# A change to a kernel

A Trainium2 kernel in raw Bass. Each change is traced through the code before it is run; then its result is given, and at the end why.

## The inputs

From the reference program:

~~~python
kernel_name = 'mk_vit_tower_d1_tok_img4096_r4_70a930'
~~~

The reference program's inputs, by name, type and shape:

~~~text
x: float32 [16, 128, 64, 2]
L0_tok_log_dt: float32 [128]
L0_tok_B: float32 [128, 64, 2]
L0_tok_inv_A_real: float32 [128, 64]
L0_tok_A_imag: float32 [128, 64]
L0_attn_Wq: float32 [1024, 1024]
L0_attn_bq: float32 [1024]
L0_attn_Wk: float32 [1024, 1024]
L0_attn_bk: float32 [1024]
L0_attn_Wv: float32 [1024, 1024]
L0_attn_bv: float32 [1024]
L0_attn_Wo: float32 [1024, 1024]
L0_attn_bo: float32 [1024]
L0_ffn_gate_q: int32 [2752, 1024]
L0_ffn_gate_scale: float32 [2752]
L0_ffn_gate_A: float32 [1024, 32]
L0_ffn_gate_B: float32 [32, 2752]
L0_ffn_up_q: int32 [2752, 1024]
L0_ffn_up_scale: float32 [2752]
L0_ffn_up_A: float32 [1024, 32]
L0_ffn_up_B: float32 [32, 2752]
L0_ffn_down_q: int32 [1024, 2752]
L0_ffn_down_scale: float32 [1024]
L0_ffn_down_A: float32 [2752, 32]
L0_ffn_down_B: float32 [32, 1024]
~~~

## The kernel

This version passes the check below. Parts that the changes do not touch are left out, as marked.

~~~python
import math
from contextlib import ExitStack
import concourse.bass as bass
from concourse import mybir
F32 = mybir.dt.float32
F32R = mybir.dt.float32r
F16 = mybir.dt.float16
BF16 = mybir.dt.bfloat16
I32 = mybir.dt.int32
ALU = mybir.AluOpType
ACT = mybir.ActivationFunctionType
X = mybir.AxisListType.X
P = 128
C, H, N = 16, 128, 64
# ... lines 15 to 19 left out
EPS = 1e-5
def bc(ap, n, at):
    shape = list(ap.shape)
    shape.insert(at, n)
    return ap.unsqueeze(at).broadcast_to(shape)
def start_free(nc, sems, count):
    for sem in sems:
        nc.sync.sem_inc(sem, count)
def apart(eng, passed, *waits):
    for sem, value in waits:
        eng.wait_ge(sem, value)
    eng.sem_inc(passed, 1)
class Chain:
    def __init__(self, eng, sem):
        self.eng, self.sem, self.count, self.turn = eng, sem, 0, 0
    def loop(self, it, n):
        self.turn = it * n
    def end(self, turns, n, first):
        assert self.count - first == n, (self.count - first, n)
        self.count, self.turn = first + turns * n, 0
    def mark(self, ins):
        self.count += 1
        ins.then_inc(self.sem, 1)
        return self.count
    def now(self):
        return self.turn + self.count
    def wait(self):
        self.eng.wait_ge(self.sem, self.now())
    def after(self, ins):
        self.mark(ins)
        self.wait()
UH = 8
UNITS = H // UH
CUT = 3
TI, TJ = 8, 16
TAB = 2 * TI + TJ
STEPS_OF = [P * k for k in range(TI)] + [TJ * k for k in range(TI)] + list(range(TJ))
HALF_H = H // 2
LEAD_H = 2 * UH
def ssm_and_norm(nc, ssm, cr, ci, h0_dram, xn_hi, xn_lo, ident, w_first, wv_first, b_first, first, rooms):
    sems = []
    with ExitStack() as st:
        sb = rooms.filler("v2", "small")
        def sem(name):
            sems.append(nc.alloc_semaphore(name))
            return sems[-1]
        two = range(2)
        par = sb("ssm_par", [P, 5, H])
        cre, cim = sb("c_re", [P, H, C]), sb("c_im", [P, H, C])
        t01 = sb("ssm_t01", [P, 2, H])
        t = [t01[:, 0, :], t01[:, 1, :]] + [sb(f"ssm_t{k}", [P, H]) for k in range(2, 12)]
        nrm0 = sb("n_nrm0", [P, D])
        er, ek, ew = (nrm0[:, 2 * H * k:2 * H * (k + 1)].rearrange("p (a h) -> p a h", a=2) for k in range(3))
        steps = sb("table_steps", [P, TAB])
        half = [sb(f"half{k}", [P, 1]) for k in range(7)]
        phase, mag = sb("phase", [P, H, TAB]), sb("magnitude", [P, H, TAB])
        tab1 = first.w[:].rearrange("p a b c n -> p (a b c n)").bitcast(F32).rearrange("p (h k) -> p h k", k=TAB)
        tab2 = first.wv[:].rearrange("p a b n -> p (a b n)").bitcast(F32).rearrange("p (h k) -> p h k", k=TAB)
        a1, a2, at = (sb(n, [P, H, TI]) for n in ("a1", "a2", "a_tmp"))
        series, taylor, inverse_square = sb("series", [P, 2, H]), sb("taylor", [P, 6, 2]), sb("inverse_square", [P, H])
        phase_room = phase[:].rearrange("p h k -> p (h k)").rearrange("p (s n) -> p s n", n=UH * P)
        mag_room = mag[:].rearrange("p h k -> p (h k)").rearrange("p (s n) -> p s n", n=UH * P)
        w = [[phase_room[:, 2 * s + k, :] for k in two] for s in two]
        v = [mag_room[:, s, :] for s in two]
        xt = [sb(f"n_xt{s}", [P, KT * C, UH]) for s in two]
        tok = [sb(f"n_tok{s}", [P, D]) for s in two]
        nrm = [nrm0[:], mag_room[:, 3, :]]
        total, square, minus_mean, std = ([sb(f"n_{n}{s}", [P, 1]) for s in two] for n in ("total", "square", "mean", "std"))
        rs = [sb(f"n_rs{s}", [P, 2]) for s in two]
        eps = sb("n_eps", [P, 1])
        with ExitStack() as tables_only:
            phase_ps = [tables_only.enter_context(nc.psum_tensor(f"phase_ps{k}", [P, HALF_H, TAB], F32)) for k in two]
        ps = [st.enter_context(nc.psum_tensor(f"ssm_ps{s}", [P, UH // 2, P], F32)) for s in two]
        v_second = st.enter_context(nc.psum_tensor("v_second", [P, UH // 2 * P], F32))
        cuts_room = st.enter_context(nc.psum_tensor("cuts", [P, 4, UH * P // 8], F32))
        cuts = cuts_room[:, 0:2, :].rearrange("p s (h k) -> p s h k", k=TI)
        ab_ps = cuts_room[:, 2, :].rearrange("p (k h) -> p k h", k=2)
        at_ps = cuts_room[:, 3, :].rearrange("p (h k) -> p h k", k=TI)
        pt = st.enter_context(nc.psum_tensor("n_pt", [P, KT, P], F32))
        pn = st.enter_context(nc.psum_tensor("n_pn", [P, KT, P], F32))
# ... lines 100 to 106 stand in the diff
        logdt, inva, aim, br, bi = (par[:, k, :] for k in range(5))
        nc.all_engine_barrier()
        block = st.enter_context(nc.Block())
        def four(room, n):
            return room.rearrange("p (h a b) -> p h a b", h=UH, b=n)
        def channels(u, start=0, end=UH):
            return slice(u * UH + start, u * UH + end)
        def heads(k):
            return slice(k * HALF_H, (k + 1) * HALF_H)
        by_dve = range(UNITS - 3, UNITS)
        def normalised(eng, u):
            if u in by_dve:
                eng.wait_ge(s_nrd, u - by_dve[0] + 1)
            elif u >= 0:
                eng.wait_ge(s_nrm, u + 1)
        def ready(u):
            return 1 + u * UH // LEAD_H if u < UNITS // 2 else HALF_H // LEAD_H + 1
        def leads(g):
            return slice(g * LEAD_H, (g + 1) * LEAD_H)
        def each(lag, k):
            return 0 <= k - lag < UNITS
        @block.sync
        def _(sp):
            sp.dma_start(first.bias[:], b_first).then_inc(first.s_bias, 16)
            sp.dma_start(par[:], ssm).then_inc(s_in, 16)
            sp.dma_start(cre[:], cr).then_inc(s_c, 16)
            sp.dma_start(cim[:], ci).then_inc(s_c, 16)
            sp.dma_start(first.raw_v[:], wv_first).then_inc(first.s_raw_v, 16)
            sp.dma_start(first.raw[:], w_first).then_inc(first.s_raw, 16)
            for u in range(UNITS):
                sp.wait_ge(s_tok, u + 1)
                sp.dma_start(h0_dram[:, channels(u), :], tok[u % 2][:]).then_inc(s_out[u % 2], 16)
                if u == UNITS - 7:
                    first.exchange(sp, 0)
            for s in two:
                sp.wait_ge(s_out[s], 8 * UNITS)
        @block.gpsimd
        def _(pool):
            for at_, count, step in ((0, TI, P), (TI, TI, TJ), (2 * TI, TJ, 1)):
                nc.gpsimd.iota(steps[:, at_:at_ + count], [[step, count]], base=0, channel_multiplier=0,
                               allow_small_or_imprecise_dtypes=True).then_inc(s_const, 1)
            chain = Chain(pool, s_pool)
            tt, ts = nc.gpsimd.tensor_tensor, nc.gpsimd.tensor_scalar
            for k in range(1, 7):
                chain.mark(nc.gpsimd.memset(taylor[:, k - 1, 0:1], (-1) ** k / math.factorial(2 * k + 1)))
                chain.mark(nc.gpsimd.memset(taylor[:, k - 1, 1:2], (-1) ** k / math.factorial(2 * k)))
            pool.wait_ge(s_in, 16)
            pool.wait_ge(s_im, 1)
            y, y2, sin, cos = t[6], t[8], series[:, 0, :], series[:, 1, :]
            chain.after(ts(y2[:], t[3][:], MAGIC, None, ALU.add))
            chain.after(ts(y2[:], y2[:], MAGIC, None, ALU.subtract))
            chain.after(tt(y[:], t[3][:], y2[:], ALU.subtract))
            chain.after(ts(y[:], y[:], math.pi, None, ALU.mult))
            chain.after(tt(y2[:], y[:], y[:], ALU.mult))
            chain.after(tt(series[:], bc(y2[:], 2, 1), bc(taylor[:, 5, :], H, 2), ALU.mult))
            for k in range(4, -1, -1):
                chain.after(tt(series[:], series[:], bc(taylor[:, k, :], H, 2), ALU.add))
                chain.after(tt(series[:], series[:], bc(y2[:], 2, 1), ALU.mult))
            chain.after(ts(series[:], series[:], 1.0, None, ALU.add))
            chain.after(tt(sin, sin, y[:], ALU.mult))
            chain.mark(tt(y[:], sin, cos, ALU.mult))
            chain.after(tt(t[7][:], sin, sin, ALU.mult))
            pool.wait_ge(s_expm, 2)
            chain.mark(ts(y[:], y[:], 2.0, None, ALU.mult))
            chain.mark(ts(t[7][:], t[7][:], -2.0, None, ALU.mult))
            chain.after(ts(t[8][:], t[4][:], 1.0, None, ALU.add))
            chain.mark(tt(t[8][:], t[8][:], t[5][:], ALU.mult))
            chain.mark(tt(t[6][:], y[:], t[4][:], ALU.mult))
            chain.after(tt(t[7][:], t[7][:], t[4][:], ALU.mult))
            chain.after(tt(t[7][:], t[7][:], t[8][:], ALU.add))
            chain.mark(tt(t[8][:], br, t[7][:], ALU.mult))
            chain.mark(tt(t[9][:], bi, t[6][:], ALU.mult))
            chain.mark(tt(t[10][:], br, t[6][:], ALU.mult))
            chain.after(tt(t[11][:], bi, t[7][:], ALU.mult))
            chain.mark(tt(t[8][:], t[8][:], t[9][:], ALU.subtract))
            chain.after(tt(t[10][:], t[10][:], t[11][:], ALU.add))
            chain.mark(tt(t[6][:], t[8][:], t[1][:], ALU.mult))
            chain.mark(tt(t[7][:], t[10][:], aim, ALU.mult))
            chain.mark(tt(t[9][:], t[8][:], aim, ALU.mult))
            chain.after(tt(t[11][:], t[10][:], t[1][:], ALU.mult))
# ... lines 187 to 198 stand in the diff
                if part == 1:
                    chain.after(tt(at[:, hs, :], bc(b[:, hs], TI, 2), tab2[:, hs, 0:TI], ALU.mult))
                if part == 2:
                    tt(a1[:, hs, :], a1[:, hs, :], at[:, hs, :], ALU.add).then_inc(s_a1, 1)
            def second_rotation(hs, part):
                if part == 0:
                    pool.wait_ge(s_a1, ready(UNITS - 1))
                    chain.mark(tt(a2[:, hs, :], bc(b[:, hs], TI, 2), tab1[:, hs, 0:TI], ALU.mult))
                if part == 1:
                    chain.after(tt(at[:, hs, :], bc(a[:, hs], TI, 2), tab2[:, hs, 0:TI], ALU.mult))
                if part == 2:
                    tt(a2[:, hs, :], a2[:, hs, :], at[:, hs, :], ALU.subtract).then_inc(s_a2, 1)
            for u in range(UNITS):
                s, ch, cut = u % 2, channels(u), channels(u, 0, CUT)
                pool.wait_ge(s_tab, 2 if u < UNITS // 2 else 5)
                if u >= 2:
                    pool.wait_ge(s_mm, 2 * (u - 1))
                nc.gpsimd.tensor_tensor(four(v[s], TJ), bc(tab1[:, ch, TI:2 * TI], TJ, 3), bc(tab1[:, ch, 2 * TI:TAB], TI, 2),
                                        ALU.mult).then_inc(s_v1, 1)
                pool.wait_ge(s_a1, ready(u))
                nc.gpsimd.tensor_tensor(four(w[s][0], C), bc(a1[:, ch, :], C, 3), bc(cre[:, ch, :], KT, 2), ALU.mult)
# ... lines 220 to 225 stand in the diff
                if 3 <= u < UNITS // 2:
                    pool.wait_ge(s_tab, 5)
                if 3 <= u < 6:
                    first_rotation(heads(1), u - 3)
                if u in (6, 7):
                    for part in ((0,) if u == 6 else (1, 2)):
                        second_rotation(heads(1), part)
            pool.wait_ge(s_v, UNITS)
            pool.wait_ge(first.s_scale_v, 1)
            for part in two:
                cols = slice(part * KT * VW // 2, (part + 1) * KT * VW // 2)
                nc.gpsimd.tensor_scalar(first.wv[:, 0, 0, cols], first.raw_v[:, cols], first.scale_v[:], None,
                                        ALU.mult).then_inc(first.s_hi_v, 1)
        @block.tensor
        def _(pe):
            def product(u, part):
                s = u % 2
                pe.wait_ge(s_v, 2 * u + part + 1)
                if part == 0:
                    pe.wait_ge(s_wp, u + 1)
                    pe.wait_ge(s_wd, u + 1)
                if u:
                    pe.wait_ge(s_ev[part], u)
                for h in range(UH // 2):
                    cols = slice((part * UH // 2 + h) * P, (part * UH // 2 + h + 1) * P)
                    for k in two:
                        last = nc.tensor.matmul(ps[part][:, h, :], v[s][:, cols], w[s][k][:, cols], start=(k == 0), stop=(k == 1))
                last.then_inc(s_mm, 1)
            def to_tokens(u):
                for part in two:
                    pe.wait_ge(s_ev[part], u + 1)
                if u:
                    pe.wait_ge(s_tok, u)
                else:
                    pe.wait_ge(s_tab, 3)
                for i in range(KT):
                    last = nc.tensor.transpose(pt[:, i, :], xt[u % 2][:, i * C:(i + 1) * C, :].rearrange("p c h -> p (c h)"), ident[:])
                last.then_inc(s_tr, 1)
            def to_features(u):
                normalised(pe, u)
                if u:
                    pe.wait_ge(s_lo, u)
                for i in range(KT):
                    last = nc.tensor.transpose(pn[:, i, :], nrm[u % 2][:, i * P:(i + 1) * P], ident[:])
                    if i + 1 == KT or (u + 1 == UNITS and i + 1 == KT // 2):
                        last.then_inc(s_trn, 1)
            for k in range(UNITS + 2):
                if each(0, k):
                    product(k, 0)
                if each(1, k):
                    to_tokens(k - 1)
                if each(0, k):
                    product(k, 1)
                if each(2, k):
                    to_features(k - 2)
        @block.scalar
        def _(act):
            act.wait_ge(s_re, 1)
            nc.scalar.activation(t[4][:], t[2][:], ACT.Exp).then_inc(s_expm, 1)
            nc.scalar.activation(t[5][:], t[2][:], ACT.Tanh, scale=0.5).then_inc(s_expm, 1)
            for k, step in enumerate(STEPS_OF):
                last = nc.scalar.activation(mag[:, :, k], t[2][:], ACT.Exp, scale=float(step))
            last.then_inc(s_mag, 1)
            act.wait_ge(s_im, 1)
            act.wait_ge(s_taken, 1)
            for k, step in enumerate(STEPS_OF):
                last = nc.scalar.activation(phase_ps[1][:, :, k], t[3][:, heads(1)], ACT.Copy, scale=float(step))
            last.then_inc(s_angle, 1)
            act.wait_ge(s_const, 3 + 15)
            i, j1, j0 = slice(0, TI), slice(TI, 2 * TI), slice(2 * TI, TAB)
            quarter = half[5]
# ... lines 297 to 302 stand in the diff
                nc.scalar.activation(phase_ps[k][:, :, i], phase_ps[k][:, :, i], ACT.Sin, scale=TWO_PI)
                nc.scalar.activation(phase_ps[k][:, :, j1], phase_ps[k][:, :, j1], ACT.Sin, scale=half[1][:])
                nc.scalar.activation(phase_ps[k][0:N, :, j0], phase_ps[k][0:N, :, j0], ACT.Sin, scale=TWO_PI)
                act.wait_ge(s_cos, k + 1)
                nc.scalar.activation(phase_ps[k][N:P, :, j0], tab2[N:P, hs, j0], ACT.Sin, scale=-TWO_PI, bias=quarter[N:P, :]).then_inc(s_trig, 1)
            nc.scalar.activation(std[0][:], eps[:], ACT.Sqrt).then_inc(s_ready, 1)
            act.wait_ge(s_ready, 1)
            def columns(u, part):
                act.wait_ge(s_mm, 2 * u + part + 1)
                if u >= 2:
                    act.wait_ge(s_tr, u - 1)
                nc.scalar.activation(xt[u % 2][:, :, part * UH // 2:(part + 1) * UH // 2], ps[part][:].rearrange("p h m -> p m h"),
                                     ACT.Copy).then_inc(s_ev[part], 1)
            def tokens(u):
                act.wait_ge(s_tr, u + 1)
                if u >= 2:
                    act.wait_ge(s_out[u % 2], 16 * (u // 2))
                    act.wait_ge(s_mean, u - 1)
                    normalised(act, u - 2)
                nc.scalar.activation(tok[u % 2][:].rearrange("p (i j) -> p i j", j=P), pt[:], ACT.Identity,
                                     accum_out=total[u % 2][:]).then_inc(s_tok, 1)
            def squares(u):
                act.wait_ge(s_mean, u + 1)
                act.wait_ge(s_tab, 5)
                if u >= 2:
                    act.wait_ge(s_trn, u - 1)
                nc.scalar.activation(nrm[u % 2], tok[u % 2][:], ACT.Square, bias=minus_mean[u % 2][:],
                                     accum_out=square[u % 2][:]).then_inc(s_sq, 1)
            def deviation(u):
                act.wait_ge(s_sq, u + 1)
                nc.scalar.activation(std[u % 2][:], square[u % 2][:], ACT.Sqrt, scale=1.0 / D, bias=eps[:]).then_inc(s_std, 1)
            def normalise(u):
                act.wait_ge(s_rs, u + 1)
                act.wait_ge(s_turn, u + 1)
                nc.scalar.activation(nrm[u % 2], tok[u % 2][:], ACT.Identity, scale=rs[u % 2][:, 0:1], bias=rs[u % 2][:, 1:2]).then_inc(s_nrm, 1)
            def high(u, tiles=slice(0, KT), done=0):
                act.wait_ge(s_trn, u + 1 + done)
                nc.scalar.activation(xn_hi[:, tiles, :].rearrange("p k (c h) -> p k c h", h=H)[:, :, :, channels(u)],
                                     pn[:, tiles, :].rearrange("p k (c h) -> p k c h", h=UH), ACT.Copy).then_inc(s_hi, 1)
            for k in range(UNITS + 3):
                if k == UNITS:
                    tokens(k - 1)
                if each(3, k):
                    if k - 3 < UNITS - 1:
                        high(k - 3)
                    else:
                        for part in two:
                            high(k - 3, slice(part * KT // 2, (part + 1) * KT // 2), part)
                if each(2, k) and k - 2 not in by_dve:
                    normalise(k - 2)
                if each(0, k):
                    columns(k, 0)
                if each(1, k) and k < UNITS:
                    tokens(k - 1)
                if each(0, k):
                    columns(k, 1)
                if each(1, k):
                    squares(k - 1)
                    deviation(k - 1)
        @block.vector
        def _(dve):
            chain = Chain(dve, s_dve)
            tt, ts, stt = nc.vector.tensor_tensor, nc.vector.tensor_scalar, nc.vector.scalar_tensor_tensor
            nc.vector.memset(eps[:], EPS).then_inc(s_const, 1)
            for k, (above, below) in enumerate(((-1.0, 1.0), (-TWO_PI, TWO_PI), (TWO_PI, -TWO_PI), (math.pi / 2, 0.0),
                                                (0.0, math.pi / 2), (math.pi / 2, math.pi / 2), (1.0, -1.0))):
                nc.vector.memset(half[k][0:N, :], above).then_inc(s_const, 1)
                nc.vector.memset(half[k][N:P, :], below).then_inc(s_const, 1)
            first.find_tops(nc, dve, chain)
            dve.wait_ge(s_in, 16)
            chain.after(ts(er, par[:, 0:2, :], -87.0, 88.0, ALU.max, ALU.min))
            chain.after(ts(ek, er, 1.0 / math.log(2.0), None, ALU.mult))
            chain.after(ts(ek, ek, MAGIC, MAGIC, ALU.add, ALU.subtract))
            chain.mark(ts(ew.bitcast(I32), ek, 127.0, 2.0 ** 23, ALU.add, ALU.mult))
            chain.after(stt(er, ek, -0.693359375, er, ALU.mult, ALU.add))
            chain.after(stt(er, ek, 2.12194440e-4, er, ALU.mult, ALU.add))
            chain.after(ts(ek, er, 1 / math.factorial(7), None, ALU.mult))
            for k in range(6, 0, -1):
                chain.after(stt(ek, ek, 1 / math.factorial(k), er, ALU.add, ALU.mult))
            chain.after(stt(t01[:], ek, 1.0, ew, ALU.add, ALU.mult))
            chain.after(tt(t[2][:], t[1][:], t[0][:], ALU.mult))
            ts(t[2][:], t[2][:], -1.0, None, ALU.mult).then_inc(s_re, 1)
            chain.after(tt(t[3][:], aim, t[0][:], ALU.mult))
            turns = phase_ps[1][:].rearrange("p h k -> p (h k)")[:, 0:H]
            chain.mark(ts(turns, t[3][:], 1.0 / (2 * math.pi), None, ALU.mult))
            chain.wait()
            ts(t[3][:], t[3][:], 1.0 / (2 * math.pi), None, ALU.mult).then_inc(s_im, 1)
            dve.wait_ge(s_im, 1)
            dve.wait_ge(s_const, 3 + 15)
            pair, j0 = slice(0, 2 * TI), slice(2 * TI, TAB)
            def phases(k):
                hs, turn = heads(k), phase_ps[k]
                if k == 0:
                    tt(turn[:], bc(turns[:, hs], TAB, 2), bc(steps[:], HALF_H, 1), ALU.mult).then_inc(s_taken, 1)
                    dve.wait_ge(s_taken, 1)
# ... lines 398 to 403 stand in the diff
                ts(tab2[N:P, hs, j0].bitcast(I32), turn[N:P, :, j0].bitcast(I32), 0x7FFFFFFF, None, ALU.bitwise_and).then_inc(s_phase, 1)
            phases(0)
            chain.mark(tt(inverse_square[:], t[1][:], t[1][:], ALU.mult))
            chain.after(tt(nrm0[:, 0:H], aim, aim, ALU.mult))
            chain.after(tt(inverse_square[:], inverse_square[:], nrm0[:, 0:H], ALU.add))
# ... lines 409 to 415 stand in the diff
                if part == 0:
                    tt(tab2[:, hs, :], phase_ps[k][:], mag[:, hs, :], ALU.mult).then_inc(s_tab, 1)
                elif part == 1:
                    tt(tab1[:, hs, :], tab1[:, hs, :], mag[:, hs, :], ALU.mult).then_inc(s_tab, 1)
                else:
                    hs = slice(HALF_H + (part - 2) * HALF_H // 2, HALF_H + (part - 1) * HALF_H // 2)
                    tt(tab1[:, hs, :], tab1[:, hs, :], mag[:, hs, :], ALU.mult).then_inc(s_tab, 1)
            def first_rotation(g):
                hs = leads(g)
                chain.mark(tt(a1[:, hs, :], bc(ab_ps[:, 0, hs], TI, 2), tab1[:, hs, 0:TI], ALU.mult))
                chain.after(tt(at_ps[:], bc(ab_ps[:, 1, hs], TI, 2), tab2[:, hs, 0:TI], ALU.mult))
                tt(a1[:, hs, :], a1[:, hs, :], at_ps[:], ALU.add).then_inc(s_a1, 1)
            def second_rotation(g):
                hs = leads(g)
                chain.mark(tt(a2[:, hs, :], bc(ab_ps[:, 1, hs], TI, 2), tab1[:, hs, 0:TI], ALU.mult))
                if g == 0:
                    dve.wait_ge(s_a1, 1)
                else:
                    dve.wait_ge(s_a2, g)
                chain.after(tt(at_ps[:], bc(ab_ps[:, 0, hs], TI, 2), tab2[:, hs, 0:TI], ALU.mult))
                tt(a2[:, hs, :], a2[:, hs, :], at_ps[:], ALU.subtract).then_inc(s_a2, 1)
            dve.wait_ge(s_mag, 1)
# ... lines 438 to 446 stand in the diff
            def slices(u):
                s, ch, hs = u % 2, channels(u), channels(u, CUT, UH)
                dve.wait_ge(s_a2, ready(u))
                if u >= 2:
                    dve.wait_ge(s_v, 2 * (u - 1))
                    dve.wait_ge(s_wd, u - 1)
                ts(cuts[:, s, 0:UH, :], tab2[:, ch, TI:2 * TI], 1.0, None, ALU.mult).then_inc(s_cut, 1)
                ts(cuts[:, s, UH + CUT:2 * UH, :], a2[:, hs, :], 1.0, None, ALU.mult).then_inc(s_cut, 1)
            def second_factor(u):
                s, hs = u % 2, channels(u, CUT, UH)
                dve.wait_ge(s_cut, 2 * (u + 1))
                if u >= 2:
                    dve.wait_ge(s_mm, 2 * (u - 1))
                tt(four(w[s][1], C)[:, CUT:UH], bc(cuts[:, s, UH + CUT:2 * UH, :], C, 3), bc(cim[:, hs, :], KT, 2),
                   ALU.mult).then_inc(s_wd, 1)
            def second_power(u, part):
                mine = slice(part * UH // 2, (part + 1) * UH // 2)
                ch = channels(u, part * UH // 2, (part + 1) * UH // 2)
                if u or part:
                    dve.wait_ge(s_v, 2 * u + part)
                return chain.mark(tt(v_second[:].rearrange("p (h a b) -> p h a b", h=UH // 2, b=TJ), bc(cuts[:, u % 2, mine, :], TJ, 3),
                                     bc(tab2[:, ch, 2 * TI:TAB], TI, 2), ALU.mult))
            def power(u, part, made):
                cols = slice(part * UH // 2 * P, (part + 1) * UH // 2 * P)
                dve.wait_ge(s_v1, u + 1)
                dve.wait_ge(s_dve, made)
                tt(v[u % 2][:, cols], v[u % 2][:, cols], v_second[:], ALU.add).then_inc(s_v, 1)
            def mean(u):
                dve.wait_ge(s_tok, u + 1)
                normalised(dve, u - 2)
                ts(minus_mean[u % 2][:], total[u % 2][:], -1.0 / D, None, ALU.mult).then_inc(s_mean, 1)
            def inverse(u):
                dve.wait_ge(s_std, u + 1)
                normalised(dve, u - 2)
                nc.vector.reciprocal(rs[u % 2][:, 0:1], std[u % 2][:]).then_inc(s_rs, 1)
                if u not in by_dve:
                    dve.wait_ge(s_rs, u + 1)
                    tt(rs[u % 2][:, 1:2], minus_mean[u % 2][:], rs[u % 2][:, 0:1], ALU.mult).then_inc(s_turn, 1)
            def normalise(u):
                dve.wait_ge(s_rs, u + 1)
                ts(nrm[u % 2], tok[u % 2][:], minus_mean[u % 2][:], rs[u % 2][:, 0:1], ALU.add, ALU.mult).then_inc(s_nrd, 1)
            def low(u, tiles=slice(0, KT), done=0):
                dve.wait_ge(s_hi, u + 1 + done)
                tt(xn_lo[:, tiles, :].rearrange("p k (c h) -> p k c h", h=H)[:, :, :, channels(u)],
                   pn[:, tiles, :].rearrange("p k (c h) -> p k c h", h=UH),
                   xn_hi[:, tiles, :].rearrange("p k (c h) -> p k c h", h=H)[:, :, :, channels(u)], ALU.subtract).then_inc(s_lo, 1)
            slices(0)
            for k in range(-1, UNITS + 3):
                if k == 1:
                    mean(0)
                if each(-1, k):
                    second_factor(k + 1)
                    made = second_power(k + 1, 0)
                if each(2, k):
                    inverse(k - 2)
                    if k - 2 in by_dve:
                        normalise(k - 2)
                if each(-1, k):
                    power(k + 1, 0, made)
                if k == UNITS:
                    mean(k - 1)
                if each(3, k):
                    if k - 3 < UNITS - 1:
                        low(k - 3)
                    else:
                        first.low(nc, dve, 0, 1)
                        for part in two:
                            low(k - 3, slice(part * KT // 2, (part + 1) * KT // 2), part)
                if each(-1, k):
                    made = second_power(k + 1, 1)
                if each(-2, k) and k not in (0, 2, 4):
                    slices(k + 2)
                if 7 <= k < 11:
                    first.find_big_quarter(nc, dve, chain, 0, k - 7)
                if k == UNITS - 3:
                    first.find_scale(nc, dve, chain, 0)
                if each(-1, k):
                    power(k + 1, 1, made)
                if k in (0, 2, 4):
                    second_rotation(k // 2 + 1)
# ... lines 527 to 536 left out
CH = 512
# ... lines 538 to 549 left out
R = 32
I = 2752
# ... lines 552 to 554 left out
HB = FULL * 2 * P + P
Q_ZERO, Q_STEP, LR_SCALE = 7.5, 0.005, 0.02
PAIRS = NCH // 2
BPP = C // PAIRS
# ... lines 559 to 585 left out
READ = Events(("gate_a", "up_a", "gate_b", "up_b"), ("gate_a", "up_a", "gate_b", "up_b"),
              ("w1", "v", "w3", "x5", "w2", "gate_a", "x7", "gate_b", "up_a"))
# ... lines 588 to 612 left out
class First:
    def __init__(self, nc, rooms, small):
# ... lines 615 to 622 left out
        self.s_bias, self.s_raw, self.s_raw_v, self.s_big_v, self.s_put_v, self.s_all_v, self.s_scale_v, self.s_hi_v, self.s_lo_v = (
            nc.alloc_semaphore("w_" + n)
# ... lines 625 to 665 left out
def power_of_two(chain, low, scale, top, least=1e-20):
# ... lines 667 to 673 left out
def layer(nc, t, out, first, rooms, small, xn_hi, xn_lo, ident, mask, h0_dram):
    def put(name, shape, dt, room, skip=0):
        return rooms.put(name, shape, dt, room, skip)
    sem = nc.alloc_semaphore
# ... lines 678 to 692 left out
    hid_dram = nc.dram_tensor("hidden_parts", (C, P, HB), F16, kind="Internal").ap()
# ... lines 694 to 759 left out
    with ExitStack() as st:
        st.enter_context(nc.psum_tensor("acc_room", [P, 4, CH], F32))
        ps_l = st.enter_context(nc.psum_tensor("ps_l", [P, 2, CH], F32))
    with ExitStack() as st:
        st.enter_context(nc.psum_tensor("acc_and_low_room", [P, 5, CH], F32))
        f2_room = st.enter_context(nc.psum_tensor("hid_f2", [P, 3 * CH], F32))
        f2 = f2_room[:, 0:KD * P].rearrange("p (k t) -> p k t", t=P)
    s_big, s_put, s_all, s_scale, s_whi, s_wlo = (sem("c_" + n) for n in ("big", "put", "all", "scale", "whi", "wlo"))
    s_proj, s_hi, s_lo, s_score, s_tr, s_pth, s_ptl, s_val, s_ox, s_ol, s_dve = (
        sem("c_" + n) for n in ("proj", "hi", "lo", "score", "tr", "pth", "ptl", "val", "ox", "ol", "dve"))
    s_mask, s_max, s_sub, s_exp, s_rc, s_prob = (
        [sem(f"c_{n}{p}") for p in two] for n in ("mask", "max", "sub", "exp", "rc", "prob"))
    s_od, s_pool = [sem(f"c_od{s}") for s in two], sem("c_pool")
    s_job, s_stat, s_square, s_lim_put, s_lim, s_wscale, s_wraw, s_woh, s_wol = (
        sem("d_" + n) for n in ("job", "stat", "square", "lim_put", "lim", "wscale", "wraw", "woh", "wol"))
    s_o = [sem(f"d_o{s}") for s in range(3)]
    s_h0, s_h1out = ([sem(f"d_{n}{s}") for s in two] for n in ("h0", "h1out"))
    s_bob, s_res, s_acc, s_h1, s_mv, s_std, s_nrm, s_trn, s_xhi, s_xlo, s_lr, s_lowh, s_lowl = (
        sem("d_" + n) for n in ("bob", "res", "acc", "h1", "mv", "std", "nrm", "trn", "xhi", "xlo", "lr", "lowh", "lowl"))
    s_araw, s_norm, s_ups, s_ahi, s_alo, s_braw, s_bhi, s_blo, s_scl, s_scaled, s_adraw, s_adhi, s_adlo = (
        sem("g_" + n) for n in ("araw", "norm", "ups", "ahi", "alo", "braw", "bhi", "blo", "scl", "scaled", "adraw", "adhi", "adlo"))
    s_lst = [sem(f"g_lst{c}") for c in range(NCH)]
    s_qraw, s_q, s_qsum, s_lraw, s_lev = (sem("g_" + n) for n in ("qraw", "q", "qsum", "lraw", "lev"))
    s_prod, s_low, s_term, s_first, s_read, s_silu, s_hid, s_hhi, s_hlo, s_inner = (
        sem("g_" + n) for n in ("prod", "low", "term", "first", "read", "silu", "hid", "hhi", "hlo", "inner"))
    s_e1, s_e2, s_e3, s_e4 = (sem(f"g_sum{n}") for n in (1, 2, 3, 4))
    s_t1h, s_t2h, s_t3h, s_t4h, s_t1l, s_t2l, s_t3l, s_t4l = (sem(f"g_t{n}{part}") for part in ("hi", "lo") for n in (1, 2, 3, 4))
    s_out = [sem(f"g_out{k}") for k in two]
    s_bdraw, s_bd, s_iact, s_ist = (sem("f_" + n) for n in ("bdraw", "bd", "iact", "ist"))
    s_parts = [sem(f"f_parts{k}") for k in four]
    s_dprod, s_dread, s_dfirst, s_half = (sem("f_" + n) for n in ("dprod", "dread", "dfirst", "half"))
    s_f1, s_f2, s_f3, s_f4 = (sem(f"f_f{n}") for n in (1, 2, 3, 4))
    s_dh = [sem(f"f_sum_hi{n}") for n in (1, 2, 3, 4)]
    s_dl = [sem(f"f_sum_lo{n}") for n in (1, 2, 3, 4)]
    s_l1, s_l2, s_l3, s_l4 = (sem(f"f_level_sum{n}") for n in (1, 2, 3, 4))
    s_h1d, s_yout = sem("f_h1d"), [sem(f"f_yout{s}") for s in two]
    s_dscl, s_dscl2, s_main, s_dlr, s_lrt, s_sum, s_y1, s_y = (
        sem("f_" + n) for n in ("dscl", "dscl2", "main", "dlr", "lrt", "sum", "y1", "y"))
# ... lines 798 to 836 left out
    def _(sp):
# ... lines 838 to 854 left out
        def load_job(q):
# ... lines 856 to 861 left out
            if q == 1:
                sp.wait_ge(s_square, 1)
# ... lines 864 to 925 left out
        def spread_low(c):
            sp.wait_ge(s_lowh, 2 * c + 2)
            sp.wait_ge(s_lowl, 2 * c + 2)
            for s in two:
                for m in two:
                    for group in four:
                        src = (lowh, lowl)[group // 2][64 * s + R * m:64 * s + R * m + R, 2 * c:2 * c + 2, :]
                        dst = lst[R * group:R * group + R, m, c * CH:(c + 1) * CH].rearrange("p (v s t) -> p v s t", s=2, t=H)[:, :, s, :]
                        sp.dma_start(dst, src).then_inc(s_lst[c], 16)
# ... lines 935 to 973 left out
        for g, (i, p) in enumerate(JOBS):
# ... lines 975 to 995 left out
            rows = slice(p * BPP, (p + 1) * BPP)
            if i < FULL:
                dst = hid_dram[rows, :, i * 2 * P:(i + 1) * 2 * P].rearrange("n p f -> p n f")
                src = hid[g % 2][:].rearrange("p n a t -> p n (a t)")
            else:
                dst = hid_dram[rows, :, i * 2 * P:HB].rearrange("n p f -> p n f")
                src = hid[g % 2][:, :, 0, :]
            sp.dma_start(dst, src).then_inc(s_out[g % 2], 16)
# ... lines 1004 to 1057 left out
        chain = Chain(pool, s_pool)
        tt = nc.gpsimd.tensor_tensor
# ... lines 1060 to 1584 left out
    def _(act):
# ... lines 1586 to 1617 left out
        def squares():
            act.wait_ge(s_job, 32)
            nc.scalar.activation(raw_v[0:2 * R, 0:D], raw_v[0:2 * R, 0:D], ACT.Square, accum_out=stat[0:2 * R, 0:1]).then_inc(s_square, 1)
# ... lines 1621 to 1748 left out
        def gate(g, c):
            act.wait_ge(s_read, READ(g, ("gate_a", "gate_b")[c]))
            rows = rows_of(g)
            nc.scalar.activation(gs[g % 2][c][rows, :], gs[g % 2][c][rows, :], ACT.Silu).then_inc(s_silu, 1)
        def high_hidden(g, c):
# ... lines 1754 to 1757 left out
            rows = rows_of(g)
            nc.scalar.activation(hid_at(g, c)[0][rows, :, :], us[g % 2][c][rows, :].rearrange("p (n t) -> p n t", t=H), ACT.Copy).then_inc(s_hhi, 1)
# ... lines 1760 to 1874 left out
    def _(dve):
        chain = Chain(dve, s_dve)
        tt, ts, stt = nc.vector.tensor_tensor, nc.vector.tensor_scalar, nc.vector.scalar_tensor_tensor
# ... lines 1878 to 2142 left out
        def hidden(g, c):
            rows = rows_of(g)
            dve.wait_ge(s_silu, 2 * g + 1 + c)
            dve.wait_ge(s_read, READ(g, "up_a" if c == 0 else "gate_b" if KINDS[g] == "seven" else "up_b"))
            tt(us[g % 2][c][rows, :], gs[g % 2][c][rows, :], us[g % 2][c][rows, :], ALU.mult).then_inc(s_hid, 1)
        def low_hidden(g, c):
            dve.wait_ge(s_hhi, 2 * g + 2 - c)
            hi, lo = hid_at(g, c)
            rows, up = rows_of(g), us[g % 2][c]
# ... lines 2152 to 2291 left out
        def add_term(n, cols):
            chain.wait()
# ... lines 2294 to 2438 left out
~~~

## The check

Each version is built for the chip and then run in the instruction-level simulator with its race detector on. The run must end, and the outputs must be finite and agree with the reference within bounds. A version can fail by a data race, a semaphore race, a deadlock, NaN or inf, wrong values, a read of memory that it has not written, or a refusal by the build. The simulator fills memory that was never written with NaN and refuses most reads of bytes that still belong to an earlier tile. The race detector takes semaphore waits and drains, with what follows from them, as order. Queue order serves between TensorE's matmuls and transposes, except in the row-tile case below; on another engine it does not order a compute instruction's write after an earlier compute instruction's read, whatever the distance. It also counts as data races, when nothing orders them, two engines on one PSUM bank and 32-partition quadrant, reads included; two matmuls from different row tiles of one tiling mode into one bank and quadrant; and two Pool instructions in which different Q7 cores both read or both write the same 16 partitions, the cores being counted from each operand's start partition. A wait on an engine's compute instruction covers its earlier compute instructions. Most reads of SBUF or PSUM bytes last written under another tensor's name are refused, padding included.

## Change 1, to the kernel above

~~~diff
--- before.py
+++ after.py
@@ -100,7 +100,7 @@
         s_in, s_c, s_const, s_dve, s_re, s_im, s_expm, s_square, s_pool, s_ab, s_turn = (
             sem("a_" + n) for n in ("in", "c", "const", "dve", "re", "im", "expm", "square", "pool", "ab", "turn"))
         s_mag, s_phase, s_cos, s_trig, s_tab = (sem("a_" + n) for n in ("mag", "phase", "cos", "trig", "tab"))
-        s_taken, s_angle, s_a1, s_a2, s_ready = (sem("a_" + n) for n in ("taken", "angle", "a1", "a2", "ready"))
+        s_taken, s_angle, s_a1, s_a2, s_ready, s_num = (sem("a_" + n) for n in ("taken", "angle", "a1", "a2", "ready", "num"))
         s_v1, s_v, s_wp, s_wd, s_mm, s_tr, s_tok, s_mean, s_sq, s_std, s_rs, s_nrm, s_trn, s_hi, s_lo, s_cut, s_nrd = (
             sem("a_" + n) for n in ("v1", "v", "wp", "wd", "mm", "tr", "tok", "mean", "sq", "std", "rs", "nrm", "trn", "hi", "lo", "cut", "nrd"))
         s_out, s_ev = ([sem(f"a_{n}{s}") for s in two] for n in ("out", "ev"))
@@ -187,12 +187,15 @@
             chain.mark(tt(t[6][:], t[7][:], t[6][:], ALU.subtract))
             chain.after(tt(t[9][:], t[9][:], t[11][:], ALU.add))
             a, b = t[7], t[8]
-            pool.wait_ge(s_square, 1)
-            chain.after(ts(t[10][N:P, :], t[6][N:P, :], -1.0, None, ALU.mult))
-            for dst, rows, of in ((a, slice(0, N), t[6]), (a, slice(N, P), t[9]), (b, slice(0, N), t[9]), (b, slice(N, P), t[10])):
-                tt(dst[rows, :], of[rows, :], inverse_square[rows, :], ALU.mult).then_inc(s_ab, 1)
-            pool.wait_ge(s_ab, 4)
+            chain.wait()
+            ts(t[10][N:P, :], t[6][N:P, :], -1.0, None, ALU.mult).then_inc(s_num, 1)
+            pool.wait_ge(s_num, 1)
             pool.wait_ge(s_c, 32)
+            def coefficients():
+                pool.wait_ge(s_square, 1)
+                for dst, rows, of in ((a, slice(0, N), t[6]), (a, slice(N, P), t[9]), (b, slice(0, N), t[9]), (b, slice(N, P), t[10])):
+                    tt(dst[rows, :], of[rows, :], inverse_square[rows, :], ALU.mult).then_inc(s_ab, 1)
+                pool.wait_ge(s_ab, 4)
             def first_rotation(hs, part):
                 if part == 0:
                     chain.mark(tt(a1[:, hs, :], bc(a[:, hs], TI, 2), tab1[:, hs, 0:TI], ALU.mult))
@@ -220,6 +223,8 @@
                 pool.wait_ge(s_a2, ready(u))
                 nc.gpsimd.tensor_tensor(four(w[s][1], C)[:, 0:CUT], bc(a2[:, cut, :], C, 3), bc(cim[:, cut, :], KT, 2),
                                         ALU.mult).then_inc(s_wp, 1)
+                if u == 0:
+                    coefficients()
                 if u in (1, 3, 5):
                     for part in range(3):
                         first_rotation(leads((u + 1) // 2), part)
@@ -297,6 +302,11 @@
             for k in two:
                 hs = heads(k)
                 act.wait_ge(s_phase, k + 1)
+                if k == 1:
+                    nc.scalar.activation(tab1[:, hs, 0:2 * TI], phase_ps[k][:, :, 0:2 * TI], ACT.Abs).then_inc(s_phase, 1)
+                    nc.scalar.activation(tab1[0:N, hs, j0], phase_ps[k][0:N, :, j0], ACT.Abs).then_inc(s_phase, 1)
+                    nc.scalar.activation(tab2[N:P, hs, j0], phase_ps[k][N:P, :, j0], ACT.Abs).then_inc(s_phase, 1)
+                    act.wait_ge(s_phase, 5)
                 nc.scalar.activation(tab1[:, hs, 0:2 * TI], tab1[:, hs, 0:2 * TI], ACT.Sin, scale=-TWO_PI, bias=quarter[:])
                 nc.scalar.activation(tab1[0:N, hs, j0], tab1[0:N, hs, j0], ACT.Sin, scale=-TWO_PI, bias=quarter[0:N, :])
                 nc.scalar.activation(tab1[N:P, hs, j0], phase_ps[k][N:P, :, j0], ACT.Sin, scale=TWO_PI).then_inc(s_cos, 1)
@@ -398,6 +408,10 @@
                 else:
                     dve.wait_ge(s_angle, 1)
                 chain.after(ts(tab1[:, hs, :], turn[:], MAGIC, MAGIC, ALU.add, ALU.subtract))
+                if k == 1:
+                    chain.wait()
+                    tt(turn[:], turn[:], tab1[:, hs, :], ALU.subtract).then_inc(s_phase, 1)
+                    return
                 chain.after(tt(turn[:], turn[:], tab1[:, hs, :], ALU.subtract))
                 chain.mark(ts(tab1[:, hs, pair].bitcast(I32), turn[:, :, pair].bitcast(I32), 0x7FFFFFFF, None, ALU.bitwise_and))
                 chain.mark(ts(tab1[0:N, hs, j0].bitcast(I32), turn[0:N, :, j0].bitcast(I32), 0x7FFFFFFF, None, ALU.bitwise_and))
@@ -409,7 +423,6 @@
             chain.after(nc.vector.reciprocal(inverse_square[:], inverse_square[:]))
             ts(inverse_square[:], inverse_square[:], 2.0, None, ALU.mult).then_inc(s_square, 1)
             phases(1)
-            a, b = t[7], t[8]
             def tables(k, part):
                 hs = heads(k)
                 dve.wait_ge(s_trig, k + 1)
@@ -438,9 +451,13 @@
             for part in two:
                 tables(0, part)
             dve.wait_ge(s_tab, 2)
-            dve.wait_ge(s_ab, 4)
-            chain.mark(ts(ab_ps[:, 0, :], a[:, heads(0)], 1.0, None, ALU.mult))
-            chain.after(ts(ab_ps[:, 1, :], b[:, heads(0)], 1.0, None, ALU.mult))
+            dve.wait_ge(s_num, 1)
+            dve.wait_ge(s_square, 1)
+            hs, upper, lower = heads(0), slice(0, N), slice(N, P)
+            chain.mark(tt(ab_ps[upper, 0, :], t[6][upper, hs], inverse_square[upper, hs], ALU.mult))
+            chain.mark(tt(ab_ps[lower, 0, :], t[9][lower, hs], inverse_square[lower, hs], ALU.mult))
+            chain.after(tt(ab_ps[upper, 1, :], t[9][upper, hs], inverse_square[upper, hs], ALU.mult))
+            chain.mark(tt(ab_ps[lower, 1, :], t[10][lower, hs], inverse_square[lower, hs], ALU.mult))
             first_rotation(0)
             second_rotation(0)
             dve.wait_ge(s_c, 32)
~~~

### Trace

1. The hunks in order.
 - Semaphores: one new name, `s_num` (a_num).
 - Pool set-up: the wait on `s_square` moves into `coefficients()`; the negation into `t[10][N:P, :]` now increments `s_num`; the four products into `a`, `b` (`t[7]`, `t[8]`) and the wait `s_ab` 4 move into the same function.
 - Pool loop: `coefficients()` runs at `u == 0`, after the write of `w[0][1]`.
 - ACT: three Abs activations for `k == 1`, from `phase_ps[1]` into `tab1` and `tab2`, each incrementing `s_phase`, then a wait for 5.
 - DVE `phases`: for `k == 1` it returns after the subtraction, which increments `s_phase`.
 - DVE: `a, b` is removed.
 - DVE: the two copies into `ab_ps` become four half-partition products, and the `s_ab` wait becomes `s_num` and `s_square`.

2. Semaphore `s_num`. One increment, by Pool's `ts(t[10][N:P, :], ...)`; waits for 1 on Pool and DVE. Only one increment can meet them. The full number of semaphores allocated cannot be formed, since allocations are left out; the growth is one.

3. Are `t[6]`, `t[9]` and `t[10]` complete when DVE reads them? `chain.mark(tt(t[6]...))` and `chain.after(tt(t[9]...))` precede; the latter waits for the Pool count, which covers both. Then `t[10]` carries `s_num`. DVE's `dve.wait_ge(s_num, 1)` therefore covers all three. No later printed Pool line overwrites them: `coefficients()` writes only `t[7]` and `t[8]`, whose last readers finished under the same chain wait.

4. `inverse_square` is read by Pool after `pool.wait_ge(s_square, 1)` inside the function and by DVE after `dve.wait_ge(s_square, 1)`. Its writer, the doubling `ts`, carries that increment. Ordered on both engines.

5. Deadlock over the move? Pool at `u = 0` waits `s_tab` 2, `s_a1` 1 and `s_a2` 1. DVE raises these from `tables(0, ...)`, `first_rotation(0)` and `second_rotation(0)`; the two rotations need `s_num` and `s_square`, both raised before Pool enters the loop or by DVE itself. DVE no longer needs `s_ab`. No cycle there. Pool's own use of `a` and `b` starts at `u = 1` with `first_rotation(leads(1), part)`, after the wait `s_ab` 4.

6. ACT Abs. `phases(0)` raises `s_phase` to 1, `phases(1)` to 2. ACT waits 2 at `k = 1`, issues three Abs (3, 4, 5) and waits 5. The wait for 2 can be met only by DVE's two increments, as ACT's own come later. `tab1[:, heads(1), :]` was DVE's rounded turn, read by the subtraction that carries the increment, so overwriting is ordered. Regions: columns 0:16 on all rows, j0 on rows 0:64 into `tab1`, j0 on rows 64:128 into `tab2`, as the three bitwise operations did. The following Sin calls read them after the wait for 5.

7. PSUM banks. `phase_ps` has 64 × 32 × 4 bytes = 8 KiB per tensor, four banks each. `ps` takes two banks, `v_second` one, `cuts_room` 4 × 128 × 4 = 2 KiB one more: all lie in the space of the first `phase_ps` if placed in that order. `ab_ps` is written after `dve.wait_ge(s_tab, 2)`, which follows `s_trig` 1, so ACT has left `phase_ps[0]`. ACT's new Abs reads sit in `phase_ps[1]`, with DVE back there only after `s_trig` 2.

8. The new products' operands: `ab_ps[lower, 0, :]`, `t[9][lower, hs]`, `inverse_square[lower, hs]` all start at partition 64, the upper ones at 0. Both SBUF inputs of each start in the same quadrant, and the output is fp32. Legal.

9. Does every product into `ab_ps` complete before its reader? Call the DVE chain count before them n.
 - Product 1 (`ab_ps[upper, 0]`): mark, n+1.
 - Product 2 (`ab_ps[lower, 0]`): mark, n+2.
 - Product 3 (`ab_ps[upper, 1]`): `chain.after`, n+3, then DVE waits for n+3.
 - Product 4 (`ab_ps[lower, 1]`): `chain.mark`, n+4, no wait.
 `first_rotation(0)` follows at once: `chain.mark(tt(a1..., bc(ab_ps[:, 0, hs]...)))` is n+5 and reads plane 0, covered. Next `chain.after(tt(at_ps[:], bc(ab_ps[:, 1, hs], TI, 2), ...))` reads plane 1 on all 128 partitions, rows 64:128 included, and `after` waits only behind that instruction. Between product 4 and this read stands no wait: `mark` only increments.

10. Could the one instruction between them serve? The Trainium skill's VectorE page says that the pipeline drain does not make a same-engine read after write safe; it reports that one intervening DVE operation removed the staleness in the measured cases. Between two compute instructions the check, however, takes as order only semaphore waits and drains, with what follows from them, and queue order only between TensorE's matmuls and transposes, the row-tile case apart. So the write of `ab_ps[lower, 1, 0:16]` by product 4 and its read by the `at_ps` product are unordered on every run. The removed code ended its pair with `chain.after`, covering both planes.

11. Pool's neighbours at `u = 0`. Before `coefficients()` stand products on all 128 partitions into `v[0]`, `w[0][0]`, `w[0][1]`; none is waited for by Pool, and `s_square` comes from DVE. The product into `a[N:P]` starts at partition 64, so counted from its operands its core 0 serves partitions 64 to 79, which core 4 serves in the `w[0][1]` product. Different cores read and write the same 16 partitions with no wait between: a second race under the check's Pool rule. Behind it, `pool.wait_ge(s_ab, 4)` closes the other side.

12. Weighing: the phase work and the hand-over through `s_num` hold. Two unordered pairs remain, both of the data-race kind: DVE's fourth `ab_ps` product against the read in `first_rotation(0)`, met first, and Pool's half-partition products behind `w[0][1]`. Neither depends on timing for the detector, so a data race is the forecast.

Verdict before the run: it fails with a data race (chance of passing: 4 in 100).

### Result

The version failed with a data race.

~~~text
RaceCondition: Single-core race (core 0)
READ(cuts) without proper synchronization with prior op WRITE(cuts) which is DVE instruction #56, but this READ is only synchronized with DVE instructions through #55.
Prior Instruction I-1634 : DVE TensorTensor wait:S[a_dve]>=32 out=[dt.float32@cuts_set+33088:[[512, 64], [1, 64]]] in=[dt.float32@ssm_t10_96_set+8192:[[128, 64], [1, 64]], dt.float32@inverse_square_114_set+8192:[[128, 64], [1, 64]]] op=AluOpType.mult  update:S[a_dve]++1
Current Instruction I-1636 : DVE TensorTensor out=[dt.float32@cuts_set+384:[[512, 128], [1, 128]]] in=[dt.float32@cuts_set+320:[[512, 128], [1, 16], [0, 8]], dt.float32@w_v_52_set:[[4096, 128], [32, 16], [1, 8]]] op=AluOpType.mult  update:S[a_dve]++1
~~~

## Trying a fix

Steps 9 and 10 found this: I-1634 is the fourth `ab_ps` product, DVE instruction #56, and I-1636, synchronized only through #55, is the `at_ps` product reading plane 1 at offset 320. Step 11's unwaited Pool products after `w[0][1]` need a wait too.

~~~diff
--- before.py
+++ after.py
@@ -193,4 +193,5 @@
             pool.wait_ge(s_c, 32)
             def coefficients():
+                pool.wait_ge(s_wp, 1)
                 pool.wait_ge(s_square, 1)
                 for dst, rows, of in ((a, slice(0, N), t[6]), (a, slice(N, P), t[9]), (b, slice(0, N), t[9]), (b, slice(N, P), t[10])):
@@ -458,5 +459,5 @@
             chain.mark(tt(ab_ps[lower, 0, :], t[9][lower, hs], inverse_square[lower, hs], ALU.mult))
             chain.after(tt(ab_ps[upper, 1, :], t[9][upper, hs], inverse_square[upper, hs], ALU.mult))
-            chain.mark(tt(ab_ps[lower, 1, :], t[10][lower, hs], inverse_square[lower, hs], ALU.mult))
+            chain.after(tt(ab_ps[lower, 1, :], t[10][lower, hs], inverse_square[lower, hs], ALU.mult))
             first_rotation(0)
             second_rotation(0)
~~~

`chain.after` makes DVE wait for the fourth product, so both planes are complete before `first_rotation(0)`, with the chain count unchanged. `pool.wait_ge(s_wp, 1)` is met by Pool's own `w[0][1]` product at `u == 0` and covers the earlier full-height ones before work starts at partition 64. Neither wait can close a cycle. What remains is a fault in the moved ACT or Pool work that the first message hid, perhaps in left-out lines. Chance of passing: 88 in 100.

The patched version passed the check.

The run confirms the order after the fourth `ab_ps` product; the patched version was not run on a chip. The patch cures the fault and keeps the change. Its DVE wait stands earlier than the fault needs: the `a1` product, which reads only plane 0, now waits for plane 1, though a wait just before the `at_ps` product would do. `pool.wait_ge(s_wp, 1)` was not tested alone, so it is not proven necessary.

## Why change 1 failed

The check takes semaphore waits and drains as order between two DVE instructions, not queue order. Before the change, `chain.after` closed the pair of copies into `ab_ps`, covering both planes.

The rule for the second place is the check's Pool rule: two instructions in which different Q7 cores both read or both write the same 16 partitions need a wait between them. Before the change, `chain.after` on the `t[10][N:P, :]` negation stood directly before the half-partition products.

On a chip the outcome of the DVE fault is unclear: the Trainium skill's VectorE page says the pipeline drain does not make a same-engine read after write safe, yet one intervening operation removed staleness in its measured cases, and here one operation, the `a1` product, intervenes. Not run.

The trace in hindsight. Steps 9 and 10 decided it, with n = 29. Steps 3 to 6 hold on a recount. Step 11's second fault, half-partition Pool products behind the `w[0][1]` product, was never reported, since the run stopped at the first; it is likely, and the patched version puts a wait before them. Step 2 rested on left-out allocations, and the patched version, which keeps `s_num`, shows that the total fits. Its pass with the Abs hunks and the `s_num` hand-over settles those for the simulator.

To carry over. When one full-height write is split into half-partition writes, check that a wait which covers the last half stands before the first instruction that reads that half; a wait behind the reader does not serve. On Pool, count the cores from each operand's start partition, and check that a wait separates two instructions wherever different cores both read or both write the same 16 partitions, as with work starting at partition 64 next to full-height work.
